# A change to a kernel

A Trainium2 kernel in raw Bass. Each change is traced through the code before it is run; then its result is given, and at the end why.

## The inputs

From the reference program:

~~~python
kernel_name = 'mk_gnn_resnorm_d4_gnn_r8_260f5a'
~~~

The reference program's inputs, by name, type and shape:

~~~text
x: float32 [1250, 512]
src: int32 [21250]
dst: int32 [21250]
edge_attr_4: float32 [21250, 4]
edge_attr_8: float32 [21250, 8]
L0_gnn_W_gat: float32 [512, 512]
L0_gnn_att_src: float32 [8, 64]
L0_gnn_att_dst: float32 [8, 64]
L0_gnn_gat_bias: float32 [512]
L0_gnn_bn_gamma: float32 [512]
L0_gnn_bn_beta: float32 [512]
L0_gnn_W_skip: float32 [512, 512]
L0_gnn_b_skip: float32 [512]
L1_gnn_W_up0: float32 [128, 128]
L1_gnn_W_up1: float32 [128, 128]
L1_gnn_W_mlp1: float32 [8, 64]
L1_gnn_W_mlp2: float32 [64, 64]
L1_gnn_W_mlp3: float32 [64, 64]
L1_gnn_W_mlp4: float32 [64, 512]
L1_gnn_W_out0: float32 [256, 128]
L1_gnn_W_out1: float32 [256, 128]
L2_gnn_W: float32 [512, 512]
L2_gnn_a: float32 [1024, 1]
L2_gnn_base_w: float32 [512, 512]
L2_gnn_spline_w: float32 [512, 512, 8]
L3_gnn_w: float32 [512, 1024]
~~~

## The kernel

This version passes the check below. Parts that the changes do not touch are left out, as marked.

~~~python
import numpy as np
import concourse.bass as bass
from concourse import mybir
from contextlib import ExitStack
N, D, E = 1250, 512, 21250
H, C = 8, 64
MUL, HID = 128, 64
NP, NB = 125, 10
KT = D // 128
EC = E // NP
GT = 4
GS = GT * 128
G = (E + NB * (GS - 1)) // GS
# ... lines 14 to 22 left out
NSPL = 8
# ... lines 24 to 35 left out
NBK = 2 * NB
NPAIR = NT // 2
WP = 4
SKIP0 = 3
NQ = 4
NDG = G // 2
# ... lines 42 to 47 stand in the diff
assert NP * NB == N and NP * EC == E and ROUNDS * SB == EC and ROUNDS % 2 == 1
class Chain:
    def __init__(self, eng, sem):
        self.eng, self.sem, self.n, self.i, self.per, self.at = eng, sem, 0, None, 0, 0
    def link(self, ins):
        ins.then_inc(self.sem, 1)
        self.at += 1
        if self.i is None:
            self.n, self.at = self.n + self.at, 0
            self.eng.wait_ge(self.sem, self.n)
        else:
            self.eng.wait_ge(self.sem, self.i * self.per + (self.n + self.at))
# ... lines 60 to 64 left out
        self.i, self.per, self.at = i, per, 0
    def leave(self, times):
        assert self.at == self.per, (self.at, self.per)
        self.n += times * self.per
        self.i, self.at = None, 0
def build(nc, a, out):
    f32, i32, u32 = mybir.dt.float32, mybir.dt.int32, mybir.dt.uint32
    f32r = mybir.dt.float32r
    i16 = mybir.dt.int16
    bf16, f16, u16 = mybir.dt.bfloat16, mybir.dt.float16, mybir.dt.uint16
    ALU = mybir.AluOpType
    ACT = mybir.ActivationFunctionType
    X = mybir.AxisListType.X
    ctx = ExitStack()
    with ctx:
        def sb(name, shape, dt=f32):
            return ctx.enter_context(nc.sbuf_tensor(name, shape, dt))
        def dram(name, shape, dt=f32):
            return nc.dram_tensor(name, shape, dt, kind="Internal").ap()
        def sem(name):
            return ctx.enter_context(nc.semaphore(name))
        recs = dram("recs", (128 * NT, RW))
        as_rows = dram("as_rows", (2 * H, N))
        uv_rows = dram("uv_rows", (2 * H, N))
        den_rows = dram("den_rows", (H, N))
# ... lines 90 to 96 stand in the diff
        cnt_s = sb("cnt_s", [NP, NB, N], u16)
        gld = sb("gld", [128, 2, TP * RW])
        gpk = sb("gpk", [1, 2, G // 2], i32)
# ... lines 100 to 108 left out
        upper = sb("upper", [128, 128])
        ones = sb("ones", [128, 192])
        iota_src = sb("iota_src", [128, N], f16)
        iota_dst = sb("iota_dst", [128, NP], f32)
# ... lines 113 to 123 stand in the diff
            words = size if dt in (f32, f32r, i32, u32) else (size + 1) // 2
            assert off + words <= ARENA
            v = arena[:shape[0], off:off + words]
            if dt != f32:
                v = v.bitcast(dt)
            if len(shape) == 3:
                v = v.rearrange("p (a b) -> p a b", a=shape[1])
            if len(shape) == 4:
                v = v.rearrange("p (a b c) -> p a b c", a=shape[1], b=shape[2])
            return v
        PS = ctx.enter_context(nc.psum_tensor("PS", [128, 8, 512], f32))
# ... lines 135 to 141 left out
        pos = nxt([NP, EC], u32)
# ... lines 143 to 145 left out
        tot, base = nxt([NP, NBK]), nxt([NP, NBK])
# ... lines 147 to 149 left out
        assert o[0] <= 12000
        b_rows = at(12000, [128, D])
        xT = at(13000, [128, KT, N])
        w_gat, w_skip = at(18000, [128, KT, D]), at(20048, [128, KT, D])
        att_d = at(22096, [128, KT, 2 * H])
        wgT = at(26000, [128, KT, D])
        h_sb = at(23120, [NP, NB, D])
        wa = sb("wa", [128, KT, 32])
        rows4 = cnt_s[:, 2:4, :].rearrange("p a n -> p (a n)").bitcast(f32)
        blk_i, dl_i = at(12520, [NP, EC], i32), at(12790, [NP, EC], i32)
        blk_e = at(12700, [NP, EC], f16)
        mask_e = cnt_s[:].rearrange("p b n -> p (b n)")[:, 0:NDB * EC].rearrange("p (b e) -> p b e", b=NDB)
        cum_e = cnt_d[:, 0:NDB * EC].bitcast(f16).rearrange("p (b e) -> p b e", b=NDB)
        val_e = at(1020, [NP, NDB, EC], u16)
        mask_k, cum_k, val_k = at(1020, [NP, NBK, EC], u16), at(2720, [NP, NBK, EC], f16), at(4420, [NP, NBK, EC], u16)
# ... lines 165 to 214 left out
        ring = at(10240, [128, 2 * GT, D])
        xT1 = at(14336, [128, KT, N])
        xup_st = at(19500, [NP, 2, D])
# ... lines 218 to 225 left out
        gidx = sb("gidx", [128, 2, TP], u32)
# ... lines 227 to 229 left out
        t2, e2 = at(15000, [NP, 2, HB * NP]), at(23000, [NP, 2, HB * NP])
        wa2 = sb("wa2", [128, KT, 32])
        rows4b = at(0, [128, N])
        w_l2, w2T = at(26976, [128, KT, D]), at(20600, [128, KT, D])
# ... lines 234 to 242 left out
        w_sp = at(12500, [128, 2, KT * D])
        basis_at = [at(o, [128, KT * HB * NP]) for o in (27000, 5000)]
        silu_at = (basis_at[0], at(7500, [128, KT * HB * NP]))
# ... lines 246 to 256 stand in the diff
        s_asb_free = sem("s_asb_free")
        s_asb_in0 = sem("s_asb_in0")
        s_asb_in1 = sem("s_asb_in1")
# ... lines 260 to 281 left out
        s_fin_ok = sem("s_fin_ok")
# ... lines 283 to 318 left out
        s_p3_ok = sem("s_p3_ok")
# ... lines 320 to 373 left out
        s_wl2_in = sem("s_wl2_in")
# ... lines 375 to 381 left out
        s_xt_cp = sem("s_xt_cp")
        s_xt_ps = sem("s_xt_ps")
# ... lines 384 to 387 left out
        s_y1_cp = sem("s_y1_cp")
        s_y1_ps = sem("s_y1_ps")
        s_y2_cp = sem("s_y2_cp")
# ... lines 391 to 396 stand in the diff
        block = ctx.enter_context(nc.Block())
        NCH = -(-NDG // DGB) * 4
        def width(blk):
# ... lines 400 to 432 left out
        def bass_row(v, p):
            return v.rearrange("(a n) -> a n", a=1).to_broadcast([p, v.shape[0]])
        @block.sync
        def _(sp):
# ... lines 437 to 440 left out
            sp.dma_start(x_sb[:, HB:, :], a["x"].rearrange("(b p) n -> p b n", p=NP)[:, HB:, :]).then_inc(s_x_in1, 16)
# ... lines 442 to 465 left out
            def load_row(h):
                sp.dma_start(as_b[:, h % 2, :], as_rows[h:h + 1, :].to_broadcast([NP, N])).then_inc(s_asb_in0, 16)
# ... lines 468 to 480 left out
            for q in range(2):
                sp.dma_start(UV[:, 1, q, :], uv_rows[1 + q * H:2 + q * H, :].to_broadcast([NP, N])).then_inc(s_uv_in1, 16)
            with sp.Fori(0, H // 2 - 1) as i:
                for par in range(2):
                    sp.wait_ge(s_uv_free, i * 2 + (par + 3))
                    for q in range(2):
                        sp.dma_start(UV[:, par, q, :], uv_rows[bass.ds(i * 2 + (par + 2 + q * H), 1), :].to_broadcast([NP, N]))\
# ... lines 488 to 495 left out
            sp.dma_start(w_l2, kview(a["L2_gnn_W"])).then_inc(s_wl2_in, 16)
            sp.dma_start(a2r[:], a["L2_gnn_a"].rearrange("(r p) k -> r (p k)", p=128)).then_inc(s_wl2_in, 16)
            def load_h3(pair, par):
                sp.dma_start(h3[:, par, :], h3_rows[bass.ds(pair, 1), :, :].rearrange("q p n -> (q p) n"))\
                  .then_inc(s_h3_in0 if par == 0 else s_h3_in1, 16)
            def load_recs(pair, par):
                sp.dma_start(gld[:, par, :], recs.rearrange("(p i t) k -> i p (t k)", i=NDG, t=TP)
                             [bass.ds(pair, 1), :, :].rearrange("i p k -> (i p) k"))\
# ... lines 504 to 510 left out
            with sp.Fori(0, G // 4 - 1) as i:
# ... lines 512 to 518 left out
            def spline_weights(q, slot):
                sp.dma_start(w_sp[:, slot, :].rearrange("p (k n) -> p k n", k=KT),
                             spl[bass.ds(q, 1), :, :, :].rearrange("q p k n -> (q p) k n"))\
                  .then_inc(s_wsp_in0 if slot == 0 else s_wsp_in1, 16)
            spline_weights(0, 1)
# ... lines 524 to 529 stand in the diff
                    spline_weights(i * 2 + (par + 2), 1 - par)
            with sp.Fori(0, NSPL // 2) as i:
                for par in range(2):
                    sp.wait_ge(s_sp_free, i * 2 + (NSPL + par + 1))
                    spline_weights(i * 2 + par, 1 - par)
            wl3 = a["w_l3T"].rearrange("(q k p) n -> q p k n", p=128, q=2)
            sp.wait_ge(s_silu_ok, 3)
            sp.wait_ge(s_sv_ok, 2 * NSPL)
            sp.dma_start(w_near, wl3[1]).then_inc(s_wl2_in, 16)
# ... lines 539 to 544 stand in the diff
            sp.wait_ge(s_out_done, 16 * NB)
        @block.gpsimd
        def _(pool):
            pool.memset(upper[:], 1.0)
            pool.memset(ident[:], 0.0)
            pool.memset(ones[:], 1.0)
# ... lines 551 to 558 left out
            for r in range(4):
                pool.memset(w64[:, r:r + 1], float(64 ** r))
            for r in range(WP):
                pool.memset(w32[:, r:r + 1], float(32 ** r))
            pool.memset(gidx[:], 0).then_inc(s_const0, 1)
            pool.iota(iota_src[:], pattern=[[1, N]], base=0, channel_multiplier=0, allow_small_or_imprecise_dtypes=True)
            pool.iota(iota_dst[:], pattern=[[1, NP]], base=0, channel_multiplier=0, allow_small_or_imprecise_dtypes=True)
# ... lines 566 to 571 stand in the diff
            pool.affine_select(out=ident[:], in_=ident[:], compare_op=ALU.not_equal, fill=1.0, base=0,
                               pattern=[[-1, 128]], channel_multiplier=1).then_inc(s_consts, 1)
            pool.wait_ge(s_recs_clear, 16 * NQ)
            pool.wait_ge(s_rec_ok, 1)
            for c in range(EC):
                j, sent = c // SB, s_scattered0 if (c // SB) % 2 == 0 else s_scattered1
                if c % SB == 0 and j >= 2:
                    pool.wait_ge(sent, 16 * SB * (j // 2))
                    pool.nop(nofuse=True)
                pool.indirect_dma_start(out=recs, out_offset=bass.IndirectOffsetOnAxis(pos[:, c:c + 1], 0),
                                        in_=rec[:, c, :], in_offset=None).then_inc(sent, 16)
            for h in range(HROWS + 2, H):
                pool.wait_ge(s_asb_free, h + 1)
                pool.nop(nofuse=True)
                pool.dma_start(as_b[:, h % 2, :], as_rows[h:h + 1, :].to_broadcast([NP, N]))\
# ... lines 587 to 589 left out
            with pool.Fori(0, H // 2 - 1) as i:
                pool.wait_ge(s_head_free, i * 2 + 4)
                pool.nop(nofuse=True)
                for q in range(2):
                    pool.dma_start(den_rows[bass.ds(i * 2 + q, 1), :], drow[q * C:q * C + 1, :]).then_inc(s_den_io, 16)
                pool.wait_ge(s_den_io, i * 96 + 32)
                pool.nop(nofuse=True)
                pool.dma_start(dcol[:], den_rows[bass.ds(i * 2, 2), :].rearrange("h (p j) -> p h j", p=NP)).then_inc(s_den_io, 16)
                pool.wait_ge(s_rrow_ok, i + 1)
                pool.nop(nofuse=True)
                pool.dma_start(rec_rows[bass.ds(i * 2, 2), :].rearrange("h (p j) -> p h j", p=NP), rcol[:]).then_inc(s_den_io, 16)
                pool.wait_ge(s_den_io, i * 96 + 64)
                pool.wait_ge(s_norm_ok, i + 1)
                pool.nop(nofuse=True)
                for q in range(2):
                    pool.dma_start(rrow[q * C:(q + 1) * C, :], rec_rows[bass.ds(i * 2 + q, 1), :].to_broadcast([C, N]))\
                        .then_inc(s_den_io, 16)
            pool.wait_ge(s_head_free, H + 1)
            pool.nop(nofuse=True)
            pool.dma_start(den_rows[H - 2:H - 1, :], drow[0:1, :]).then_inc(s_den_io, 16)
            pool.wait_ge(s_den_io, DEN_IO + 16)
            pool.nop(nofuse=True)
            pool.dma_start(dcol[:, 0, :], den_rows[H - 2:H - 1, :].rearrange("h (p j) -> p (h j)", p=NP)).then_inc(s_den_io, 16)
            pool.wait_ge(s_rrow_ok, H // 2)
            pool.nop(nofuse=True)
# ... lines 615 to 617 left out
            pool.nop(nofuse=True)
            pool.dma_start(rrow[0:C, :], rec_rows[H - 2:H - 1, :].to_broadcast([C, N])).then_inc(s_den_io, 16)
            pool.wait_ge(s_pv_done, WR + H * NB)
            pool.memset(acc, 0.0).then_inc(s_acc_zero, 1)
            with pool.Fori(0, G // 4) as i:
                for par in range(2):
                    pool.wait_ge(s_gld_in0 if par == 0 else s_gld_in1, i * 16 + 16)
                    pool.nop(nofuse=True)
                    g3 = gld[:, par, :]
                    pool.wait_ge(s_sel_ok, i * (2 * TP) + (TP * par + TP))
                    pool.nop(nofuse=True)
                    pool.tensor_copy(gidx[:, par, :], g3.bitcast(u32).rearrange("p (t k) -> p t k", k=RW)[:, :, R_SRCI])
# ... lines 630 to 634 left out
                    pool.nop(nofuse=True)
                    for m in range(TP):
                        if m % 2 == 0:
                            pool.wait_ge(s_prod_ok, i * (2 * TP) + (TP * par + m + 2))
                            pool.nop(nofuse=True)
                        pool.indirect_dma_start(out=ring[:, m, :], out_offset=None, in_=xup,
# ... lines 641 to 648 stand in the diff
            def uv_transposes(src, nr, done, b0):
                for b in range(NB):
                    ins = t.transpose(PS[:nr, b0 + b // 4, (b % 4) * NP:(b % 4 + 1) * NP], src[:, b, 0:nr], ident[:NP, :NP])
# ... lines 652 to 654 left out
            t.matmul(PS[:NP, 1, 0:NDB], upper[:NP, :NP], tot_e[:], start=True, stop=True)
            t.matmul(PS[:, 1, 64:64 + NDB], ones[:NP, 0:128], tot_e[:], start=True, stop=True).then_inc(s_order_ps, 1)
            def count_order():
                pe.wait_ge(s_tot_ok, 2)
                t.matmul(PS[:NP, 0, 0:NBK], upper[:NP, :NP], tot, start=True, stop=True)
                t.matmul(PS[:, 0, 32:32 + NBK], ones[:NP, 0:128], tot, start=True, stop=True).then_inc(s_order_ps, 1)
# ... lines 661 to 669 left out
            def x_block(b):
                if b % HB == 0:
# ... lines 672 to 723 left out
            t.matmul(PS[:NBK, 3, 8:9], gbase[0:1, :], ones[0:1, 0:1], start=True, stop=True).then_inc(s_gc_ps, 1)
# ... lines 725 to 935 left out
            for b in range(NB + 3):
                if b == 5:
                    pe.wait_ge(s_wl2_in, 32)
# ... lines 939 to 1056 left out
            for hf in range(2):
                pe.wait_ge(s_uv2_in, 6 + 4 * (hf + 1))
                for k in range(NB):
                    pe.wait_ge(s_p2_ok, hf * NB + k + 1)
                    for f in range(2):
                        ins = agg_part(x_feat(k, f), 4 * hf + 2 * f, k, hf * HB * NP, (hf + 1) * HB * NP)
                        if k == NB - 1:
                            ins.then_inc(s_l2_agg, 1)
            def column_sums():
                pe.wait_ge(s_l2_cp, 4)
                pe.wait_ge(s_psum_ok, NB - 1)
                for q in range(3):
                    n0, n1 = q * 512, min(N, (q + 1) * 512)
                    ins = t.matmul(PS[:, 5 + q, 0:n1 - n0], ones[:NP, 0:128], Psum[:, n0:n1], start=True, stop=True)
# ... lines 1071 to 1081 left out
            def spline_product(half, b, k, lhs, w, first):
                return t.matmul(PS[:NP, y2_bank(half, b), :], lhs[:, (k * HB + b) * NP:(k * HB + b + 1) * NP],
                                w[:, k * D:(k + 1) * D], start=(first and k == 0), stop=False, skip_group_check=True)
            def spline_step(half, i, par):
                slot = 1 - par
                pe.wait_ge(s_wsp_in0 if slot == 0 else s_wsp_in1, i * 16 + 16 * (4 * half + 1))
                pe.wait_ge(s_basis_ok, i * 2 + (NSPL * half + par + 1))
                for b in range(HB):
# ... lines 1090 to 1092 left out
            pe.wait_ge(s_wl2_in, 48)
            pe.wait_ge(s_silu_ok, 1)
            for k in range(KT):
                if k == KT - 1:
                    pe.wait_ge(s_silu_ok, 2)
                for b in range(HB):
                    ins = spline_product(0, b, k, silu_at[0], base_w, True)
            ins.then_inc(s_sp_free, 1)
            with pe.Fori(0, NSPL // 2) as i:
                for par in range(2):
                    spline_step(0, i, par)
            pe.wait_ge(s_silu_ok, 3)
            for b in range(HB):
                if b == 3:
# ... lines 1107 to 1115 stand in the diff
                    pe.wait_ge(s_xt_cp, 3 * NB + b - 1)
                for k in range(KT):
                    ins = t.transpose(PS[:, 1 + b % 2, k * 128:k * 128 + NP], x_sb[:, b, k * 128:(k + 1) * 128], ident[:NP, :NP])
# ... lines 1119 to 1151 stand in the diff
            act.dma_start(x_sb[:, 0:HB, :], a["x"].rearrange("(b p) n -> p b n", p=NP)[:, 0:HB, :]).then_inc(s_x_in, 16)
            act.dma_start(w_gat, kview(a["L0_gnn_W_gat"])).then_inc(s_w0_in, 16)
            def ln_sqrt(layer, b):
                act.wait_ge(s_ln_var, (layer - 1) * NB + b + 1)
                A(rstd[:, b:b + 1], mv[:, b, 1:2], ACT.Sqrt, bias=epsc[:NP, :]).then_inc(s_ln_sd, 1)
            def evac_T(dst, done, copied, banks, n0, layer, then):
                if layer:
                    ln_sqrt(layer, 0)
                for b in range(NB):
                    if layer and b + 1 < NB:
                        ln_sqrt(layer, b + 1)
                    act.wait_ge(done, n0 + b + 1)
                    A(dst[:, :, b * NP:(b + 1) * NP],
                      PS[:, banks[b % 2], :].rearrange("p (k n) -> p k n", k=KT)[:, :, 0:NP], ACT.Copy).then_inc(copied, 1)
# ... lines 1166 to 1169 left out
            def evac_uv(dst, nr, b0, ok, done):
                act.wait_ge(done, 1)
                for q in range(3):
                    n0, n1 = q * 4 * NP, min(N, (q + 1) * 4 * NP)
                    ins = A(dst[:, n0:n1], PS[:nr, b0 + q, 0:n1 - n0], ACT.Copy)
                ins.then_inc(ok, 1)
            def scale_lanes(j):
# ... lines 1177 to 1179 left out
                for n in range(SB):
                    r, e, c = (j % SBUFS) * PR + n // 2, n % 2, j * SB + n
                    ins = A(lane_dl[:, r, :, e], lane_oh[:, r, :, e], ACT.Copy, scale=dl1[:, c:c + 1])
                ins.then_inc(s_lane_cp, 1)
            def gat_out(b):
                act.wait_ge(s_h_ps, b + 1)
                A(h_sb[:, b, :], PS[:NP, 6 + b % 2, :], ACT.Copy).then_inc(s_h_cp, 1)
            def w_transposed(c):
                act.wait_ge(s_wt_ps, c + 1)
                A(wgT[:, c, :], PS[:, 2 + c % 2, :], ACT.Copy).then_inc(s_wa_cp, 1)
            for b in range(NB):
                act.wait_ge(s_xt_ps, b + 1)
                A(xT[:, :, b * NP:(b + 1) * NP],
                  PS[:, 4 + b % 2, :].rearrange("p (k n) -> p k n", k=KT)[:, :, 0:NP], ACT.Copy).then_inc(s_xt_cp, 1)
            for b in range(HB):
# ... lines 1195 to 1199 left out
            A(wa[:, :, 0:2 * H], PS[:, 2, 0:KT * 2 * H].rearrange("p (k n) -> p k n", k=KT), ACT.Copy).then_inc(s_wa_cp, 1)
            for b in range(HB, NB - 2):
                gat_out(b)
            def quad_out(q, bank):
                n0, n1 = q * 512, min(N, (q + 1) * 512)
                act.wait_ge(s_r4_ps, q + 1)
                A(rows4[:, n0:n1], PS[:NP, bank, 0:n1 - n0], ACT.Copy).then_inc(s_r4_cp, 1)
            def rows_out(q):
                n0, n1 = q * 512, min(N, (q + 1) * 512)
                act.wait_ge(s_rows_ps, q + 1)
                A(rows16[:, n0:n1], PS[:2 * H, 2 + q % 2, 0:n1 - n0], ACT.Copy).then_inc(s_rows_cp, 1)
# ... lines 1211 to 1224 left out
            def counts_out(n):
# ... lines 1226 to 1229 left out
                A(cnt_ev[:, n % 3, :], psv, ACT.Copy).then_inc(s_cnt_left, 1)
            def skip_out(b):
                act.wait_ge(s_skip_ps, b + 1)
                A(x_sb[:, b, :], PS[:NP, 6 + b % 2, :], ACT.Copy).then_inc(s_skip_cp, 1)
            for n in range(NPAIR):
                counts_out(n)
                if n == 1:
                    act.wait_ge(s_cols_ps, 1)
                    A(sc[:].rearrange("p b n -> p (b n)"), PS[:NP, 6, 0:NB * 2 * H], ACT.Copy).then_inc(s_cols_cp, 1)
# ... lines 1239 to 1241 left out
            def cast_counts(b):
                if b >= 2:
                    act.wait_ge(s_cntt_ps, 3 * (b - 1))
                A(cnt_f[:, b % 2, :], cd[:, b, :], ACT.Copy).then_inc(s_cntf_ok, 1)
            act.wait_ge(s_cnt_flushed, NPAIR)
            cast_counts(0)
            for b in range(NB):
                if b + 1 < NB:
                    cast_counts(b + 1)
                for q in range(3):
                    u, j0, j1 = 3 * b + q, 4 * q, min(NB, 4 * q + 4)
                    act.wait_ge(s_cntt_ps, u + 1)
                    A(cnt_s[:, j0:j1, b * NP:(b + 1) * NP],
                      PS[:NP, 6 + u % 2, 0:(j1 - j0) * NP].rearrange("p (j n) -> p j n", n=NP), ACT.Copy).then_inc(s_cnts_cp, 1)
# ... lines 1256 to 1262 left out
            def feat_in(blk):
# ... lines 1264 to 1267 left out
                A(fT[:, blk % 2, 0:w], PS[:, 0, 0:w], ACT.Copy).then_inc(s_ft_cp, 1)
# ... lines 1269 to 1297 left out
            def rows_in(dst, n):
                for q in range(2):
                    for c in range(3):
                        n0, n1 = c * 4 * NP, min(N, (c + 1) * 4 * NP)
                        act.wait_ge(s_uvt2_ps, n + 3 * q + c + 1)
                        A(dst[:, q, n0:n1], PS[:NP, 3 * q + c, 0:n1 - n0], ACT.Copy).then_inc(s_uv2_in, 1)
# ... lines 1304 to 1358 left out
            def xup_out(b):
# ... lines 1360 to 1362 left out
                A(xup_st[:, b % 2, :], PS[:NP, 2 + b % 2, :], ACT.Copy, scale=float(MUL) ** -0.5).then_inc(s_xup_cp, 1)
                if b == 3:
                    act.wait_ge(s_wt_ps, KT + 2)
                    A(a2[:].rearrange("p q t -> p (q t)"), PS[:, 1, 0:2 * KT], ACT.Copy).then_inc(s_wa_cp, 1)
                if 4 <= b < 4 + KT:
                    act.wait_ge(s_wt_ps, KT + (b - 4) + 3)
                    A(w2T[:, b - 4, :], PS[:, b % 2, :], ACT.Copy).then_inc(s_wa_cp, 1)
            evac_T(xT1, s_xt_ps, s_xt_cp, (4, 5), NB, 1, xup_out)
            act.wait_ge(s_wt_ps, 2 * KT + 3)
            A(wa2[:, :, 0:2], PS[:, 5, 0:KT * 2].rearrange("p (k n) -> p k n", k=KT), ACT.Copy).then_inc(s_wa_cp, 1)
            act.wait_ge(s_w1_in, 16 * 6)
            A(w_o0[:, 1, :], w_o0[:, 1, :], ACT.Copy, scale=3.0 ** -0.5).then_inc(s_wo_ok, 1)
# ... lines 1375 to 1387 left out
            def x2_in(b):
                act.wait_ge(s_xt_ps, 2 * NB + b + 1)
                A(xT2[:, :, b * NP:(b + 1) * NP],
                  PS[:, 6 + b % 2, :].rearrange("p (k n) -> p k n", k=KT)[:, :, 0:NP], ACT.Copy).then_inc(s_xt_cp, 1)
            m5 = msgT.rearrange("p (h j) (b n) -> p h j b n", h=2, n=DB)
            def msg_in(b):
                for h in range(2):
                    act.wait_ge(s_mt_ps, 2 * b + h + 1)
                    A(m5[:, h, :, 4 * b:4 * b + 4, :].rearrange("p j b n -> p b j n"),
                      PS[:, 2 * (b % 2) + h, :].rearrange("p (b j n) -> p b j n", b=4, n=DB), ACT.Copy).then_inc(s_mt_cp, 1)
# ... lines 1398 to 1406 left out
            for q in range(3):
                n0, n1 = q * 512, min(N, (q + 1) * 512)
                act.wait_ge(s_r4_ps, 4 + q)
                A(rows4b[:, n0:n1], PS[:, q, 0:n1 - n0], ACT.Copy).then_inc(s_r4_cp, 1)
            for q in range(3):
                n0, n1 = q * 512, min(N, (q + 1) * 512)
                act.wait_ge(s_st_ps, q + 1)
                A(st_b[:, n0:n1], PS[:NP, 3 + q, 0:n1 - n0], ACT.Copy).then_inc(s_st_ok, 1)
            act.wait_ge(s_cols_ps, 2)
            A(sc[:, :, 0:2], PS[:NP, 6, 0:NB * 2].rearrange("p (b n) -> p b n", n=2), ACT.Copy).then_inc(s_cols_cp, 1)
            HW = HB * NP
            def half_rows(hf):
                for q in range(2):
                    for c in range(2):
                        n0, n1 = hf * HW + c * 4 * NP, hf * HW + min(HB, 4 * (c + 1)) * NP
                        act.wait_ge(s_uvt2_ps, 6 + 4 * hf + 2 * q + c + 1)
                        A(UV2[:, q, n0:n1], PS[:NP, 4 * hf + 2 * q + c, 0:n1 - n0], ACT.Copy).then_inc(s_uv2_in, 1)
# ... lines 1424 to 1431 left out
            for hf in range(2):
                for f in range(2):
                    b0 = 4 * hf + 2 * f
                    act.wait_ge(s_l2_agg, 2 * hf + f + 1)
                    A(aggT[:, f, hf * HW:(hf + 1) * HW], PS[:, b0:b0 + 2, :].rearrange("p a n -> p (a n)")[:, 0:HW], ACT.Copy)\
                        .then_inc(s_l2_cp, 1)
            act.wait_ge(s_l2_agg, 6)
            A(aggT[:, 2, :], PS[:, 0:3, :].rearrange("p a n -> p (a n)")[:, 0:N], ACT.Copy).then_inc(s_l2_cp, 1)
            def as3(v):
                return v.rearrange("p (k n) -> p k n", k=KT)
            for half in range(2):
# ... lines 1443 to 1451 left out
                with act.Fori(0, NSPL // 2) as i:
                    for par in range(2):
                        act.wait_ge(s_cslot_ok, i * 2 + (8 * half + par + 1))
                        A(as3(sv), av, ACT.Abs, scale=KAPPA / STEP, bias=cslot[:, par:par + 1]).then_inc(s_sv_ok, 1)
                        act.wait_ge(s_sa_ok, i * 4 + (16 * half + 2 * par + 1))
                        A(sa2, sa, ACT.Square).then_inc(s_sq2_ok, 1)
                        act.wait_ge(s_sa_ok, i * 4 + (16 * half + 2 * par + 2))
# ... lines 1459 to 1465 stand in the diff
                  PS[:, 1 + b % 2, :].rearrange("p (k n) -> p k n", k=KT)[:, :, 0:NP], ACT.Copy).then_inc(s_xt_cp, 1)
            for b in range(HB):
# ... lines 1468 to 1478 stand in the diff
        def _(dve):
            v = nc.vector
            ch = Chain(dve, s_dve_chain)
# ... lines 1482 to 1488 left out
            link(v.tensor_scalar(dl_i, dsti, DB - 1, None, ALU.bitwise_and))
            link(v.tensor_copy(blk_e, blk_i))
            for b in range(NDB):
                ins = v.tensor_scalar(mask_e[:, b, :], blk_e, float(b), None, ALU.is_equal)
# ... lines 1493 to 1496 left out
            v.tensor_tensor(tot_e[:, 1:NDB], cum_e[:, 1:NDB, EC - 1], cum_e[:, 0:NDB - 1, EC - 1], ALU.subtract).then_inc(s_tot_ok, 1)
# ... lines 1498 to 1509 left out
            link(v.tensor_tensor_scan(gend_e[:], ones[:, :NDB], ngf_e[:], 0.0, ALU.mult, ALU.add))
            link(v.tensor_tensor(gbase_e[:], gend_e[:], ngf_e[:], ALU.subtract))
            link(v.tensor_scalar(ngf_e[:], gbase_e[:], 128.0, -1.0, ALU.mult, ALU.add))
            link(v.tensor_tensor(ngf_e[:NP, 1:NDB], ngf_e[:NP, 1:NDB], cum_e[:, 0:NDB - 1, EC - 1], ALU.subtract))
            v.tensor_tensor(base_e[:], PS[:NP, 1, 0:NDB], ngf_e[:NP], ALU.add).then_inc(s_order_cp, 1)
            dve.wait_ge(s_order_cp, 1)
            link(v.tensor_copy(pair_e[:], base_e[:].unsqueeze(2).to_broadcast([NP, NDB, 2])))
# ... lines 1517 to 1519 left out
            link(v.tensor_tensor(as_pairs(val_s), as_pairs(cum_e), pair_e[:].unsqueeze(2).to_broadcast([NP, NDB, EC // 2, 2]),
# ... lines 1521 to 1548 left out
            v.tensor_tensor(tot[:, 1:NBK], cum_k[:, 1:NBK, EC - 1], cum_k[:, 0:NBK - 1, EC - 1], ALU.subtract).then_inc(s_tot_ok, 1)
# ... lines 1550 to 1557 left out
            v.tensor_tensor(base, PS[:NP, 0, 0:NBK], ngf[:NP], ALU.add).then_inc(s_order_cp, 1)
# ... lines 1559 to 1575 left out
            for j in range(ROUNDS):
# ... lines 1577 to 1584 left out
                v.tensor_tensor(lane_oh[:, rs], numbers(128), of_pairs(lane_f, 128), ALU.is_equal).then_inc(s_lane_ok, 1)
# ... lines 1586 to 1607 left out
            v.tensor_scalar(gblk[:], PS[0:1, 7, G:G + NPAIR // WP], -float(1 + 32 + 32 ** 2 + 32 ** 3), None, ALU.add).then_inc(s_gc_cp, 1)
# ... lines 1609 to 1613 left out
            def dst_onehots(w):
                if w >= 2:
                    dve.wait_ge(s_cnt_ps, WP * (w - 1))
                v.tensor_tensor(oh_dst[:, w % 2 * WP:(w % 2 + 1) * WP],
                                iota2[:, 0:2 * NP].rearrange("p (c t) -> p c t", t=2).unsqueeze(1).to_broadcast([128, WP, NP, 2]),
                                srt_d[:, 2 * WP * w:2 * WP * (w + 1)].rearrange("p (a t) -> p a t", t=2).unsqueeze(2)
                                .to_broadcast([128, WP, NP, 2]), ALU.is_equal).then_inc(s_oha_ok, 1)
# ... lines 1621 to 1784 left out
            def layernorm(layer, add, had=0):
                n0 = (layer - 1) * NB
                for b in range(NB + 1):
# ... lines 1788 to 1790 left out
                    if b >= 1:
                        dve.wait_ge(s_ln_sd, n0 + b)
                        link(v.reciprocal(rstd[:, b - 1:b], rstd[:, b - 1:b]))
                        v.tensor_scalar(x_sb[:, b - 1, :], x_sb[:, b - 1, :], mv[:, b - 1, 0:1], rstd[:, b - 1:b],
                                        ALU.subtract, ALU.mult).then_inc(s_x_ok, 1)
# ... lines 1796 to 1812 left out
            def products(m, par, n, n_pair, n_gath):
# ... lines 1814 to 1816 left out
                if m % 4 == 0:
                    dve.wait_ge(s_sel_ok, n + (2 * TP - 4))
                    dl = gslot[:, par, :].rearrange("p (t k) -> p t k", k=RW)[:, m:m + 4, R_DL:R_DL + 1]
                    v.tensor_tensor(eq4[:, m // 4, :].rearrange("p (t n) -> p t n", t=4),
                                    iota_dst[:, 0:DB].unsqueeze(1).to_broadcast([128, 4, DB]),
                                    dl.to_broadcast([128, 4, DB]), ALU.is_equal).then_inc(s_eq_ok, 1)
# ... lines 1823 to 1828 left out
                v.tensor_tensor(pr[:, :, 1:4, :], w[:, 1:4:2, :].unsqueeze(2).to_broadcast([128, 2, 3, MUL]),
                                xg[:, 1:4, :].unsqueeze(1).to_broadcast([128, 2, 3, MUL]), ALU.mult).then_inc(s_prod_ok, 1)
# ... lines 1831 to 1893 left out
            for u in range(2 * NB + 1):
# ... lines 1895 to 1899 left out
                if u >= 1:
                    k, cols = (u - 1) % NB, slice((u - 1) // NB * HW, ((u - 1) // NB + 1) * HW)
# ... lines 1902 to 1905 left out
            link(v.tensor_reduce(deg[:], cd, X, ALU.add))
# ... lines 1907 to 1916 left out
            for half in range(2):
                cols = slice(half * HB * NP, (half + 1) * HB * NP)
# ... lines 1919 to 1921 left out
            def basis_step(half, i, par):
                slot = 1 - par
                v.tensor_copy(cslot[:, par:par + 1], cen[:, bass.ds(i * 2 + par, 1)]).then_inc(s_cslot_ok, 1)
                dve.wait_ge(s_sv_ok, i * 2 + (8 * half + par + 1))
                v.tensor_scalar(sa, sv, 2 * KAPPA, 2 * KAPPA, ALU.min, ALU.subtract).then_inc(s_sa_ok, 1)
                v.tensor_scalar(sbb, sv, KAPPA, KAPPA, ALU.min, ALU.subtract).then_inc(s_sa_ok, 1)
# ... lines 1928 to 1932 left out
                v.scalar_tensor_tensor(basis_at[slot], sb2, 4.0, sa2, ALU.mult, ALU.subtract).then_inc(s_basis_ok, 1)
            def add3(b):
                v.tensor_tensor(x_sb[:, b, :], x_sb[:, b, :], PS[:NP, y2_bank(b // HB, b % HB), :], ALU.add).then_inc(s_y2_cp, 1)
            def scale3(b):
                dve.wait_ge(s_ln_sd, 2 * NB + b + 1)
                link(v.reciprocal(rstd[:, b:b + 1], rstd[:, b:b + 1]))
                v.tensor_scalar(x_sb[:, b, :], x_sb[:, b, :], mv[:, b, 0:1], rstd[:, b:b + 1],
                                ALU.subtract, ALU.mult).then_inc(s_x_ok, 1)
            with dve.Fori(0, NSPL // 2) as i:
                ch.enter(i, 4)
                for par in range(2):
                    basis_step(0, i, par)
            ch.leave(NSPL // 2)
# ... lines 1946 to 1951 stand in the diff
                            add3(b)
            dve.wait_ge(s_y2_cp, HB)
            for b in range(HB + 1):
                if b < HB:
# ... lines 1956 to 1961 stand in the diff
                    add3(b)
                    dve.wait_ge(s_y2_cp, b + 1)
                    ln_stats(b)
# ... lines 1965 to 1977 stand in the diff
            layernorm(4, add4)
_INS = ("x", "src", "dst", "edge_attr_4", "edge_attr_8", "L0_gnn_W_gat", "L0_gnn_att_src", "L0_gnn_att_dst",
        "L0_gnn_gat_bias", "L0_gnn_bn_gamma", "L0_gnn_bn_beta", "L0_gnn_W_skip", "L0_gnn_b_skip",
        "L1_gnn_W_up0", "L1_gnn_W_up1", "L1_gnn_W_mlp1", "L1_gnn_W_mlp2", "L1_gnn_W_mlp3", "L1_gnn_W_mlp4",
        "L1_gnn_W_out0", "L1_gnn_W_out1", "L2_gnn_W", "L2_gnn_a")
def kernel(**inputs):
# ... lines 1984 to 2000 left out
    out = nc.dram_tensor("out", (N, D), _mybir.dt.float32, kind="ExternalOutput").ap()
# ... lines 2002 to 2004 left out
~~~

## The check

Each version is built for the chip and then run in the instruction-level simulator with its race detector on. The run must end, and the outputs must be finite and agree with the reference within bounds. A version can fail by a data race, a semaphore race, a deadlock, NaN or inf, wrong values, a read of memory that it has not written, or a refusal by the build. The simulator fills memory that was never written with NaN and refuses most reads of bytes that still belong to an earlier tile. The race detector takes semaphore waits and drains, with what follows from them, as order. Queue order serves between TensorE's matmuls and transposes, except in the row-tile case below; on another engine it does not order a compute instruction's write after an earlier compute instruction's read, whatever the distance. It also counts as data races, when nothing orders them, two engines on one PSUM bank and 32-partition quadrant, reads included; two matmuls from different row tiles of one tiling mode into one bank and quadrant; and two Pool instructions in which different Q7 cores both read or both write the same 16 partitions, the cores being counted from each operand's start partition. A wait on an engine's compute instruction covers its earlier compute instructions. Most reads of SBUF or PSUM bytes last written under another tensor's name are refused, padding included.

## Change 1, to the kernel above

~~~diff
--- before.py
+++ after.py
@@ -42,6 +42,11 @@
 DGB = 4
 NSM = 17
 AHEAD = 3
+EXACT = 4096
+MAXBIG = 8
+ZB = (3, 4, 5, 6, 7, 0)
+SB4 = (1, 2, 7, 6)
+assert E // (EXACT + 1) <= MAXBIG
 assert NB % WR == 0 and G % 4 == 0
 HB = NB // 2
 assert E + NDB * 127 <= NT * 128 and G % 4 == 0
@@ -90,7 +95,10 @@
         rec_rows = dram("rec_rows", (H, N))
         h3_rows = dram("h3_rows", (G // 2, 128, GS))
         xup = dram("xup", (N, D))
+        cnt_rows = dram("cnt_rows", (N, N), u16)
+        z_rows = dram("z_rows", (2 * N, D))
         x_sb = sb("x_sb", [NP, NB, D])
+        cnt_at = -(-nc.sbuf_base // 32) * 32
         cnt_all = sb("cnt_d", [128, NB * SPAN], u16)
         cnt_d = cnt_all[:NP, :]
         base_w = cnt_all[:, 0:2 * KT * D].bitcast(f32)
@@ -113,11 +121,18 @@
         gblk = sb("gblk", [1, NPAIR // WP], i32)
         w32, gcol_k = sb("w32", [NBK, WP]), sb("gcol_k", [NBK, 1])
         epsc = sb("epsc", [128, 1])
+        outdeg, big, keep = (sb(name, [NP, NB]) for name in ("outdeg", "big", "keep"))
+        btot, bend, bslot = (sb(name, [NP, NB]) for name in ("btot", "bend", "bslot"))
+        bsel, bnode = sb("bsel", [NP, NB, MAXBIG]), sb("bnode", [NP, NB, MAXBIG])
+        blist, bred = sb("blist", [NP, 2, 128]), sb("bred", [NP, 2, MAXBIG])
+        node_no = sb("node_no", [NP, NB])
+        bidx_c, bidx_z, bvalid = sb("bidx_c", [128, 1], u32), sb("bidx_z", [128, 1], u32), sb("bvalid", [128, 1])
         mv = sb("mv", [NP, NB, 2])
         bst = sb("bst", [NP, NB, 6])
         rstd = sb("rstd", [NP, NB])
         deg = sb("deg", [NP, NB])
         ARENA = 29550
+        arena_at = -(-nc.sbuf_base // 32) * 32
         arena = sb("arena", [128, ARENA])
         def at(off, shape, dt=f32):
             size = int(np.prod(shape[1:]))
@@ -246,11 +261,17 @@
         sv, sa, sbb, sa2, sb2 = (at(o, [128, KT * HB * NP]) for o in (10000, 0, 2500, 21600, 24100))
         cen = sb("cen", [128, NSPL])
         cslot = sb("cslot", [128, 2])
-        w_near, w_self = at(16600, [128, KT, D]), at(0, [128, KT, D])
-        cnt50 = at(4100, [NP, NB, N])
-        z_sb = at(18700, [NP, NB, D])
-        fin = at(2100, [NP, 2, D])
-        xT3 = at(24000, [128, KT, N])
+        w_self = at(0, [128, KT, D])
+        w_near = at(16848, [128, KT, D])
+        cnt50 = nc.alloc_sbuf_tensor_at("cnt50", [128, NB, N], f32r, offset=arena_at + 4 * 4328)
+        z_hi = nc.alloc_sbuf_tensor_at("z_hi", [128, NB, D], f32r, offset=arena_at + 4 * 18896)
+        z_lo = nc.alloc_sbuf_tensor_at("z_lo", [128, NB, D], f32r, offset=cnt_at)
+        big_z = nc.alloc_sbuf_tensor_at("big_z", [128, D], f32r, offset=cnt_at + 4 * NB * D)
+        big_cnt = nc.alloc_sbuf_tensor_at("big_cnt", [128, N], f32r, offset=arena_at + 4 * 3072)
+        big_row = cnt_all[:, 2 * (NB + 1) * D:2 * (NB + 1) * D + N]
+        big_zrow = at(29020, [128, D])
+        fin = at(2048, [NP, 2, D])
+        xT3 = at(24016, [128, KT, N])
         s_acc_done = sem("s_acc_done")
         s_acc_zero = sem("s_acc_zero")
         s_aggT_ok = sem("s_aggT_ok")
@@ -391,6 +412,12 @@
         s_y3_cp = sem("s_y3_cp")
         s_y3_ps = sem("s_y3_ps")
         s_z_cp = sem("s_z_cp")
+        s_zlo_ok = sem("s_zlo_ok")
+        s_big_ok = sem("s_big_ok")
+        s_big_ps = sem("s_big_ps")
+        s_cntrow_out = sem("s_cntrow_out")
+        s_zrow_out = sem("s_zrow_out")
+        s_bigrow_in = sem("s_bigrow_in")
         s_z_ps = sem("s_z_ps")
         s_gath = [sem(f"s_gath{k}") for k in range(2 * GT)]
         s_h3_out = [s_h3_out0, s_h3_out1, s_h3_out2, s_h3_out3]
@@ -524,6 +551,7 @@
             sp.wait_ge(s_psum_ok, NB)
             sp.dma_start(base_w.rearrange("p (k n) -> p k n", k=KT), kview(a["base_wT"])).then_inc(s_wl2_in, 16)
             spline_weights(1, 0)
+            sp.dma_start(cnt_rows.rearrange("(b p) n -> p b n", p=NP), cnt_s[:]).then_inc(s_cntrow_out, 16)
             with sp.Fori(0, NSPL // 2 - 1) as i:
                 for par in range(2):
                     sp.wait_ge(s_sp_free, i * 2 + (par + 3))
@@ -539,6 +567,11 @@
             sp.wait_ge(s_basis_ok, 2 * NSPL)
             sp.wait_ge(s_wl2_in, 64)
             sp.dma_start(w_self, wl3[0]).then_inc(s_wl2_in, 16)
+            for b in range(NB):
+                sp.wait_ge(s_z_cp, b + 1)
+                sp.dma_start(z_rows[b * NP:(b + 1) * NP, :], z_hi[:NP, b, :].bitcast(f32)).then_inc(s_zrow_out, 16)
+                sp.wait_ge(s_zlo_ok, b + 1)
+                sp.dma_start(z_rows[N + b * NP:N + (b + 1) * NP, :], z_lo[:NP, b, :].bitcast(f32)).then_inc(s_zrow_out, 16)
             for b in range(NB):
                 sp.wait_ge(s_x_ok, 3 * NB + b + 1)
                 sp.dma_start(out[b * NP:(b + 1) * NP, :], x_sb[:, b, :]).then_inc(s_out_done, 16)
@@ -566,6 +599,7 @@
             pool.iota(iota2[:].rearrange("p (c t) -> p c t", t=2), pattern=[[1, NT], [0, 2]], base=0, channel_multiplier=0,
                       allow_small_or_imprecise_dtypes=True)
             pool.iota(cen[:], pattern=[[1, NSPL]], base=0, channel_multiplier=0, allow_small_or_imprecise_dtypes=True)
+            pool.iota(node_no[:], pattern=[[NP, NB]], base=0, channel_multiplier=1, allow_small_or_imprecise_dtypes=True)
             pool.wait_ge(s_const0, 1)
             pool.affine_select(out=upper[:], in_=upper[:], compare_op=ALU.is_gt, fill=0.0, base=0,
                                pattern=[[1, 128]], channel_multiplier=-1)
@@ -641,8 +675,18 @@
                                                 in_offset=bass.IndirectOffsetOnAxis(gidx[:, par, m:m + 1], 0))\
                             .then_inc(s_gath[m], 16)
             pool.wait_ge(s_sp_free, 2 + 2 * NSPL)
+            pool.wait_ge(s_big_ok, 1)
             for k in range(NB):
-                pool.tensor_copy(cnt50[:, k, :], cnt_s[:, k, :]).then_inc(s_p3_ok, 1)
+                pool.tensor_scalar(cnt50[:NP, k, :], cnt_s[:, k, :], keep[:, k:k + 1], None, ALU.mult).then_inc(s_p3_ok, 1)
+            pool.wait_ge(s_big_ok, 3)
+            pool.wait_ge(s_cntrow_out, 16)
+            pool.nop(nofuse=True)
+            pool.indirect_dma_start(out=big_row, out_offset=None, in_=cnt_rows,
+                                    in_offset=bass.IndirectOffsetOnAxis(bidx_c[:, 0:1], 0)).then_inc(s_bigrow_in, 16)
+            pool.wait_ge(s_zrow_out, 16 * 2 * NB)
+            pool.nop(nofuse=True)
+            pool.indirect_dma_start(out=big_zrow, out_offset=None, in_=z_rows,
+                                    in_offset=bass.IndirectOffsetOnAxis(bidx_z[:, 0:1], 0)).then_inc(s_bigrow_in, 16)
         @block.tensor
         def _(pe):
             t = nc.tensor
@@ -1107,9 +1151,13 @@
                     pe.wait_ge(s_y2_cp, 2)
                 for k in range(KT):
                     spline_product(1, b, k, silu_at[1], base_w, True)
-            with pe.Fori(0, NSPL // 2) as i:
+            for i in range(NSPL // 2):
                 for par in range(2):
                     spline_step(1, i, par)
+                    if 2 * i + par == NSPL - 2:
+                        pe.wait_ge(s_big_ok, 1)
+                        t.matmul(PS[:NP, 0, 0:NB], upper[:NP, :NP], big[:], start=True, stop=True)
+                        t.matmul(PS[:NP, 0, 16:16 + NB], ones[:NP, 0:NP], big[:], start=True, stop=True).then_inc(s_big_ps, 1)
             def x3_transposes(b):
                 pe.wait_ge(s_x_ok, 2 * NB + b + 1)
                 if b >= 2:
@@ -1119,33 +1167,54 @@
                 ins.then_inc(s_xt_ps, 1)
             x3_transposes(0)
             x3_transposes(1)
+            pe.wait_ge(s_big_ok, 2)
+            for q in range(2):
+                ins = t.matmul(PS[:, 0, 32 + q:33 + q], blist[:, q, :], ones[:NP, 0:1],
+                               start=True, stop=True)
+            ins.then_inc(s_big_ps, 1)
             for c in range(NB):
                 pe.wait_ge(s_xt_cp, 3 * NB + c + 1)
                 if c == 0:
                     pe.wait_ge(s_wl2_in, 64)
-                if c == 1:
-                    pe.wait_ge(s_y2_cp, HB + 1)
-                if c >= 2:
-                    pe.wait_ge(s_z_cp, c - 1)
+                if c < HB:
+                    pe.wait_ge(s_y2_cp, HB + c + 1)
+                if c == HB:
+                    pe.wait_ge(s_big_ok, 3)
+                if c >= len(ZB):
+                    pe.wait_ge(s_zlo_ok, c - len(ZB) + 1)
                 for k in range(KT):
-                    ins = t.matmul(PS[:NP, 3 * (c % 2), :], xT3[:, k, c * NP:(c + 1) * NP], w_near[:, k, :],
+                    ins = t.matmul(PS[:NP, ZB[c % len(ZB)], :], xT3[:, k, c * NP:(c + 1) * NP], w_near[:, k, :],
                                    start=(k == 0), stop=(k == KT - 1))
                 ins.then_inc(s_z_ps, 1)
                 if c + 2 < NB:
                     x3_transposes(c + 2)
-            pe.wait_ge(s_z_cp, NB)
-            pe.wait_ge(s_wl2_in, 80)
-            for b in range(NB):
+            def self_part(b):
+                if b >= len(SB4):
+                    pe.wait_ge(s_y3_cp, b - len(SB4) + 1)
+                for k in range(KT):
+                    t.matmul(PS[:NP, SB4[b % len(SB4)], :], xT3[:, k, b * NP:(b + 1) * NP], w_self[:, k, :],
+                             start=(k == 0), stop=(k == KT - 1))
+            def near_part(b):
                 if b >= 2:
                     pe.wait_ge(s_y3_cp, b - 1)
-                for k in range(KT):
-                    t.matmul(PS[:NP, 4 + b % 2, :], xT3[:, k, b * NP:(b + 1) * NP], w_self[:, k, :], start=(k == 0), stop=(k == KT - 1))
                 for k in range(NB):
                     if b == 0:
                         pe.wait_ge(s_p3_ok, k + 1)
-                    ins = t.matmul(PS[:NP, b % 2, :], cnt50[:, k, b * NP:(b + 1) * NP], z_sb[:, k, :],
-                                   start=(k == 0), stop=(k == NB - 1))
-                ins.then_inc(s_y3_ps, 1)
+                    for z, first in ((z_hi, k == 0), (z_lo, False)):
+                        t.matmul(PS[:NP, 3 * (b % 2), :], cnt50[:NP, k, b * NP:(b + 1) * NP], z[:NP, k, :], start=first, stop=False)
+                if b == 0:
+                    pe.wait_ge(s_big_ok, 4)
+                    pe.wait_ge(s_z_cp, NB + 1)
+                t.matmul(PS[:NP, 3 * (b % 2), :], big_cnt[:, b * NP:(b + 1) * NP], big_z[:], start=False, stop=True).then_inc(s_y3_ps, 1)
+            pe.wait_ge(s_wl2_in, 80)
+            pe.wait_ge(s_zlo_ok, HB + 1)
+            for b in range(len(SB4) - 1):
+                self_part(b)
+            pe.wait_ge(s_zlo_ok, NB)
+            for b in range(NB):
+                near_part(b)
+                if b + len(SB4) - 1 < NB:
+                    self_part(b + len(SB4) - 1)
         @block.scalar
         def _(act):
             A = nc.scalar.activation
@@ -1459,7 +1528,7 @@
                         A(sb2, sbb, ACT.Square).then_inc(s_sq2_ok, 1)
             def z_out(b):
                 act.wait_ge(s_z_ps, b + 1)
-                A(z_sb[:, b, :], PS[:NP, 3 * (b % 2), :], ACT.Copy).then_inc(s_z_cp, 1)
+                A(z_hi[:NP, b, :], PS[:NP, ZB[b % len(ZB)], :], ACT.Copy).then_inc(s_z_cp, 1)
             def x3_in(b):
                 act.wait_ge(s_xt_ps, 3 * NB + b + 1)
                 A(xT3[:, :, b * NP:(b + 1) * NP],
@@ -1468,11 +1537,13 @@
                 ln_sqrt(3, b)
             for b in range(NB):
                 x3_in(b)
-                if b < HB:
-                    ln_sqrt(3, HB + b)
+                for c in ((HB,), (HB + 1, HB + 2), (HB + 3, HB + 4))[b] if b < 3 else ():
+                    ln_sqrt(3, c)
                 if b >= 1:
                     z_out(b - 1)
             z_out(NB - 1)
+            act.wait_ge(s_bigrow_in, 32)
+            A(big_z[:], big_zrow, ACT.Copy).then_inc(s_z_cp, 1)
             for b in range(NB):
                 ln_sqrt(4, b)
         @block.vector
@@ -1946,6 +2017,14 @@
             for i in range(NSPL // 2):
                 for par in range(2):
                     basis_step(1, i, par)
+                    n = 2 * i + par
+                    if 1 <= n <= HB:
+                        ks = slice(2 * (n - 1), 2 * n)
+                        ins = v.tensor_reduce(outdeg[:, ks], cnt_s[:, ks, :], X, ALU.add)
+                        if n == HB:
+                            link(ins)
+                            v.tensor_scalar(keep[:], outdeg[:], float(EXACT), None, ALU.is_le)
+                            v.tensor_scalar(big[:], outdeg[:], float(EXACT), None, ALU.is_gt).then_inc(s_big_ok, 1)
                     if i == 0 and par == 0:
                         dve.wait_ge(s_sp_free, NSPL + 2)
                         for b in range(HB):
@@ -1956,6 +2035,38 @@
                     ln_stats(b)
                 if b >= 1:
                     scale3(b - 1)
+            def list_big():
+                dve.wait_ge(s_big_ps, 1)
+                v.memset(blist[:], 0.0)
+                link(v.tensor_copy(btot[:], PS[:NP, 0, 16:16 + NB]))
+                link(v.tensor_tensor_scan(bend[:], ones[:NP, :NB], btot[:], 0.0, ALU.mult, ALU.add))
+                link(v.tensor_tensor(bslot[:], bend[:], btot[:], ALU.subtract))
+                link(v.tensor_tensor(bslot[:], bslot[:], PS[:NP, 0, 0:NB], ALU.add))
+                link(v.tensor_tensor(bsel[:], bslot[:].unsqueeze(2).to_broadcast([NP, NB, MAXBIG]),
+                                     iota_dst[:NP, 0:MAXBIG].unsqueeze(1).to_broadcast([NP, NB, MAXBIG]), ALU.is_equal))
+                link(v.tensor_tensor(bsel[:], bsel[:], big[:].unsqueeze(2).to_broadcast([NP, NB, MAXBIG]), ALU.mult))
+                link(v.tensor_tensor(bnode[:], bsel[:], node_no[:].unsqueeze(2).to_broadcast([NP, NB, MAXBIG]), ALU.mult))
+                v.tensor_reduce(bred[:, 0, :], bnode[:].rearrange("p k r -> p r k"), X, ALU.add)
+                link(v.tensor_reduce(bred[:, 1, :], bsel[:].rearrange("p k r -> p r k"), X, ALU.add))
+                v.tensor_copy(blist[:].rearrange("p q (g r) -> p q g r", g=4)[:, :, :, 0:MAXBIG],
+                              bred[:].unsqueeze(2).to_broadcast([NP, 2, 4, MAXBIG])).then_inc(s_big_ok, 1)
+            def index_big():
+                dve.wait_ge(s_big_ps, 2)
+                v.tensor_copy(bidx_c[:], PS[:, 0, 32:33])
+                for g in range(4):
+                    r = slice(32 * g, 32 * g + 32)
+                    v.tensor_scalar(bidx_z[r], PS[r, 0, 32:33], float(N * (g % 2)), None, ALU.add)
+                v.tensor_copy(bvalid[:], PS[:, 0, 33:34]).then_inc(s_big_ok, 1)
+            def rows_big():
+                dve.wait_ge(s_bigrow_in, 16)
+                dve.wait_ge(s_big_ok, 3)
+                v.tensor_scalar(big_row[0:64], big_row[0:64], 0x7F80, None, ALU.bitwise_and)
+                link(v.tensor_scalar(big_row[64:128], big_row[64:128], 0x7F, None, ALU.bitwise_and))
+                v.tensor_scalar(big_cnt[:], big_row, bvalid[:], None, ALU.mult).then_inc(s_big_ok, 1)
+            def z_low(b):
+                dve.wait_ge(s_z_cp, b + 1)
+                v.tensor_tensor(z_lo[:NP, b, :], PS[:NP, ZB[b % len(ZB)], :], z_hi[:NP, b, :], ALU.subtract).then_inc(s_zlo_ok, 1)
+            list_big()
             dve.wait_ge(s_sp_free, 2 * NSPL + 2)
             for b in range(HB, NB + 1):
                 if b < NB:
@@ -1965,13 +2076,18 @@
                 if b > HB:
                     scale3(b - 1)
             dve.wait_ge(s_x_ok, 3 * NB)
+            index_big()
             link(v.tensor_scalar(deg[:], deg[:], 1.0, None, ALU.max))
             link(v.reciprocal(deg[:], deg[:]))
+            for b in range(NB):
+                z_low(b)
+                if b == HB:
+                    rows_big()
             def add4(b):
                 dve.wait_ge(s_y3_ps, b + 1)
-                v.tensor_scalar(fin[:, b % 2, :], PS[:NP, b % 2, :], deg[:, b:b + 1], None, ALU.mult).then_inc(s_fin_ok, 1)
+                v.tensor_scalar(fin[:, b % 2, :], PS[:NP, 3 * (b % 2), :], deg[:, b:b + 1], None, ALU.mult).then_inc(s_fin_ok, 1)
                 dve.wait_ge(s_fin_ok, 2 * b + 1)
-                v.tensor_tensor(fin[:, b % 2, :], fin[:, b % 2, :], PS[:NP, 4 + b % 2, :], ALU.add).then_inc(s_fin_ok, 1)
+                v.tensor_tensor(fin[:, b % 2, :], fin[:, b % 2, :], PS[:NP, SB4[b % len(SB4)], :], ALU.add).then_inc(s_fin_ok, 1)
                 dve.wait_ge(s_fin_ok, 2 * b + 2)
                 v.scalar_tensor_tensor(x_sb[:, b, :], fin[:, b % 2, :], 0.0, x_sb[:, b, :], ALU.max, ALU.add).then_inc(s_y3_cp, 1)
                 dve.wait_ge(s_y3_cp, b + 1)
~~~

### Trace

1. Hunks in order.
- Constants `EXACT`, `MAXBIG`, `ZB`, `SB4`, and an assert.
- DRAM `cnt_rows` and `z_rows`; `cnt_at`.
- Small SBUF tensors, among them `blist`, `bidx_c`, `bidx_z`, `bvalid`; `arena_at`.
- Arena map redone; `cnt50`, `z_hi`, `z_lo`, `big_z`, `big_cnt` become placed f32r tensors, while `big_row` and `big_zrow` are views.
- Six semaphores.
- SP: dumps of `cnt_s`, `z_hi`, `z_lo`.
- Pool: `node_no`, scaled `cnt50`, two gathers.
- PE: half-1 spline loop unrolled with two bank-0 matmuls; z over six banks; the self and near products rearranged.
- ACT: `z_out` target, moved `ln_sqrt`, `big_z` copy.
- DVE: degrees, `list_big`, `index_big`, `rows_big`, `z_low`, new banks in `add4`.

2. Arena words. `w_self` 0..2048, `fin` 2048..3072, `big_cnt` 3072..4322, `cnt50` 4328..16828, `w_near` 16848..18896, `z_hi` 18896..24016, `xT3` 24016..29016, `big_zrow` 29020..29532, with `ARENA` 29550. Does padding under a different name reach a neighbour? `cnt50` has 50000 bytes; rounded up to 32 that is 50016, ending at word 16832, below 16848. `big_cnt` has 5000 bytes, rounded to 5024, ending at 4328 exactly. Offsets 17312, 75584 and 12288 bytes are multiples of 32. No overlap.

3. The `cnt_d` bytes: `z_lo` takes 20480 bytes and `big_z` 2048 more, ending at 22528, which is u16 index 11264. `big_row` starts at `2 * (NB + 1) * D` = 11264 and ends at 12514. `cnt_all` holds 10·SPAN; SPAN's line is left out, so the upper bound stays open (1252 or more is needed). That `nc.sbuf_base` is the current top also rests on the builder.

4. Old readers of the reused words. `cnt50` covers `sbb`, `basis_at[1]`, the second silu buffer, `sv` and `w_sp`. Pool has `pool.wait_ge(s_sp_free, 2 + 2 * NSPL)`, 18, so every spline product has finished, and with it the basis that fed it. `z_hi` covers the top of `sa2`; ACT writes it only after `s_z_ps`, and PE waited for `s_basis_ok` 16 earlier. `z_lo` overwrites `base_w`, last read by PE in half 1 before the spline steps; `z_low` waits for `s_z_cp`, which follows. `w_self` waits for `s_basis_ok` 16, and `w_near` for `s_silu_ok` 3 and `s_sv_ok` 16. The orders are transitive through waits.

5. Degrees: n runs 0..7; n = 1..5 reduce blocks 0:2 through 8:10. At n = 5 `link(ins)` waits on the last reduction, which covers the earlier ones. `keep` and `big` follow, and `s_big_ok` becomes 1. Is the u16 sum safe? The output `outdeg` is fp32. Pool reads `keep` after `s_big_ok` 1, carried by the later `big` instruction.

6. Bank 0 at spline step 6. Who last read it? `y2_bank` is left out. The old z used bank 0 with no half-1 wait, so bank 0 belongs at most to half 0. Half-0 `add3` ran at DVE n = 0, before the n = 5 increment that PE awaits. Two `start=True` matmuls share the bank, columns 0:10 and 16:26; per the Trainium skill's PSUM page `first_mm` clears bits and not data, and neither group accumulates further. DVE reaches n = 5 before PE needs it at step 6, so there is no cycle.

7. `list_big`: `upper` is strict, so columns 0:10 hold exclusive partition counts and 16:26 block totals. The scan minus `btot` gives an exclusive base. Each dependent op is linked; the memset of `blist` is covered by later links before the partial copy. Columns 32g+0..7 are filled and the rest are zero. PE waits for `s_big_ok` 2, then writes PS[:, 0, 32:34] on all 128 partitions. `index_big` waits for `s_big_ps` 2, so every row of `bidx_c`, `bidx_z` and `bvalid` is written. Unused slots index row 0 with `bvalid` 0; row N for odd g is also in range.

8. Arithmetic of big rows: groups 0 and 1 use count & 0x7F80 with z high and z low; groups 2 and 3 use count & 0x7F with z high and z low. Counts reach at most 21250, below 32768. The four products sum to count·z. `E // 4097` = 5, at most 8.

9. Z pipeline. c = 0..4 use banks 3..7 and wait for `s_y2_cp` 6..10; c = 5 uses bank 0 after `s_big_ok` 3, when `index_big` has read it; c = 6 uses bank 3 after `s_zlo_ok` 1; c = 9 uses bank 6 after `s_zlo_ok` 4. The old wait for HB+1 on bank 3 agrees with half-1 block 0 being there. The full y2 map is unseen, but the five ascending waits fit 3+b. `z_out(b)` and `z_low(b)` share a bank, separated by `s_z_cp`; neighbouring blocks use other banks. `z_low` takes one PSUM input and one SBUF input, which is legal.

10. Could ACT and DVE lock? ACT does `x3_in(0)`, sqrt 5, `x3_in(1)`, sqrt 6 and 7, `z_out(0)`, `x3_in(2)`, sqrt 8 and 9. DVE does stats 5, stats 6, scale 5, stats 7, scale 6, stats 8. Scale 5 needs sqrt 5, which precedes `x3_in(1)`; scale 6 needs sqrt 6, issued before sqrt 7 and after `x3_in(1)`, whose transposes precede the z loop. Stats 8 needs scale 6 only; stats 9 needs scale 7, with sqrt 7 done. z for c = 0 needs add 5, already reached. `x3_in(2)` needs z for c = 0 to be issued. No cycle.

11. Does `s_bigrow_in` 16 admit the wrong gather? The second gather waits for `s_zrow_out` 320, which needs `s_zlo_ok` 10, and `z_low(9)` comes after `rows_big` on DVE. So only the first can meet 16. `rows_big` runs after `z_low(5)`; z for c = 5 does not depend on it. `big_z` waits for 32, after both gathers. `s_zrow_out` is consumed only at its total.

12. Self and near parts. The first three self products go to banks 1, 2, 7 after `s_zlo_ok` 6; bank 7's z was c = 4, and banks 1 and 2 were evacuated by `x3_in`, covered by `s_xt_cp` 40. DVE is then in banks 3..6. Bank 6 is first used by `self_part(3)`, after `s_zlo_ok` 10. Middle trip: `near_part(4)` waits for `s_y3_cp` 3, so `add4(2)` has left bank 0; `self_part(7)` waits for `s_y3_cp` 4, freeing bank 6. Last trip: `near_part(9)` uses bank 3 after 8. `s_y3_ps` for b follows `self_part(b)` on PE. At b = 0 `s_zlo_ok` 10, `s_p3_ok`, `s_big_ok` 4 and `s_z_cp` 11 cover every operand. Only the first matmul starts the bank's group.

13. Remaining items. Whether an f32r write rounds as the split assumes is simulator behaviour; with high and low parts the error stays small if it does. New SBUF is about 2.3 KB; the total cannot be formed. Pool's compute operands are all SBUF and start at partition 0.

14. No fault follows from the printed lines. The riskiest access is the bank-0 sharing by list, index and z, closed by `if c == HB: pe.wait_ge(s_big_ok, 3)`. Residual risk lies in the unseen SPAN, the unseen y2 map, `nc.sbuf_base` and the space total. The forecast is a pass.

Verdict before the run: it passes the check (chance of passing: 77 in 100).

### Result

The version passed the check. It also gave the right result on a Trainium2 chip.

## Why change 1 passed

A near version failed with a data race:

~~~text
PsumBankConflict: PSUM bank conflict (core 0): Activation READ(PS) and the earlier PE WRITE(PS) both use PSUM bank 2, partitions 0-31, and nothing orders them: the earlier instruction is PE instruction #4324 and engine Activation is only synchronized with PE instructions through #4322.
Prior Instruction I-4481 :  PE Matmult out=[dt.float32@PS_set+1150:[[4096, 128], [1, 1]]] in=[dt.float32@ones_set:[[192, 125], [1, 1]], dt.float32@blist_set+128:[[256, 125], [1, 128]]] start_tensor_calc=True stop_tensor_calc=True tile_size=(128, 128) tile_position=(0, 0)  update:S[s_big_ps]++1
[cut]
~~~

From that version to this one (the hunks that bear on the fault; 5 others are left out):

~~~diff
--- before.py
+++ after.py
@@ -45,6 +45,6 @@
 EXACT = 4096
 MAXBIG = 8
-ZB = (0, 3, 4, 5, 6, 7)
-SB4 = (1, 2, 6, 7)
+ZB = (3, 4, 5, 6, 7, 0)
+SB4 = (1, 2, 7, 6)
 assert E // (EXACT + 1) <= MAXBIG
 assert NB % WR == 0 and G % 4 == 0
@@ -1169,5 +1170,5 @@
             pe.wait_ge(s_big_ok, 2)
             for q in range(2):
-                ins = t.matmul(PS[:, 2, 125 + q:126 + q], blist[:, q, :], ones[:NP, 0:1],
+                ins = t.matmul(PS[:, 0, 32 + q:33 + q], blist[:, q, :], ones[:NP, 0:1],
                                start=True, stop=True)
             ins.then_inc(s_big_ps, 1)
@@ -1176,6 +1177,8 @@
                 if c == 0:
                     pe.wait_ge(s_wl2_in, 64)
-                if 1 <= c < len(ZB):
-                    pe.wait_ge(s_y2_cp, HB + c)
+                if c < HB:
+                    pe.wait_ge(s_y2_cp, HB + c + 1)
+                if c == HB:
+                    pe.wait_ge(s_big_ok, 3)
                 if c >= len(ZB):
                     pe.wait_ge(s_zlo_ok, c - len(ZB) + 1)
@@ -1184,6 +1187,4 @@
                                    start=(k == 0), stop=(k == KT - 1))
                 ins.then_inc(s_z_ps, 1)
-                if c == 1:
-                    pe.wait_ge(s_big_ok, 3)
                 if c + 2 < NB:
                     x3_transposes(c + 2)
@@ -2052,11 +2053,11 @@
             def index_big():
                 dve.wait_ge(s_big_ps, 2)
-                v.tensor_copy(bidx_c[:], PS[:, 2, 125:126])
+                v.tensor_copy(bidx_c[:], PS[:, 0, 32:33])
                 for g in range(4):
                     r = slice(32 * g, 32 * g + 32)
-                    v.tensor_scalar(bidx_z[r], PS[r, 2, 125:126], float(N * (g % 2)), None, ALU.add)
-                v.tensor_copy(bvalid[:], PS[:, 2, 126:127]).then_inc(s_big_ok, 1)
+                    v.tensor_scalar(bidx_z[r], PS[r, 0, 32:33], float(N * (g % 2)), None, ALU.add)
+                v.tensor_copy(bvalid[:], PS[:, 0, 33:34]).then_inc(s_big_ok, 1)
             def rows_big():
-                dve.wait_ge(s_cntrow_io, 32)
+                dve.wait_ge(s_bigrow_in, 16)
                 dve.wait_ge(s_big_ok, 3)
                 v.tensor_scalar(big_row[0:64], big_row[0:64], 0x7F80, None, ALU.bitwise_and)
~~~

The place that could most easily break is the one-column product of `blist`, issued by PE right after `x3_transposes(1)`. Transposes alternate between banks 1 and 2, so after block 1 ACT is released to read bank 2 by `s_xt_ps`, and nothing makes PE wait for that read before this product.

The near version wrote `PS[:, 2, 125 + q:126 + q]` there. The message names Matmult I-4481 at `PS_set+1150`, which is 2·512 + 126, the q = 1 product, against an Activation read of bank 2 synchronised only through #4322. The reader is likely `x3_in(1)`. Its `pe.wait_ge(s_big_ok, 3)` at c == 1 comes after the write and orders only later PE work, such as the transposes of block 3.

Here the product goes to `PS[:, 0, 32 + q:33 + q]`. Since the count products were written there, only DVE has read bank 0, in `list_big`, and `pe.wait_ge(s_big_ok, 2)` covers it. `ZB` starts at 3, so z reaches bank 0 only at c = 5, behind `if c == HB: pe.wait_ge(s_big_ok, 3)`, after `index_big` has read it. The first z in each of banks 3 to 7 waits on `s_y2_cp`.

The deciding rule is the Trainium skill's PSUM page: two engines may not touch one bank and 32-partition quadrant unordered, even in disjoint columns. The message applies it.

The trace in hindsight. The forecast was right. Steps 6, 7 and 9 decided it: bank 0 passes from the count products to the list products to z, behind `s_big_ok` 2 and 3. The trace did not ask whether ACT's transpose reads could meet the list product, though its bank-0 argument leaves none there.

Step 4 is false in "`z_hi` covers the top of `sa2`": `z_hi` is 18896..24016 and `sa2` is 21600..24100, so all but its last 84 words are covered; the order cited there still holds. Step 4 is also false in saying that `cnt50` covers `sbb`: `sbb` is 2500..5000 and `cnt50` starts at 4328, so only its last 672 words are covered; the wait for `s_sp_free` 18 orders them all the same.

Steps 3, 6, 9 and 13 rested on left-out lines or a guess: `SPAN`, `y2_bank`, `nc.sbuf_base`, f32r rounding, the space total. The pass settles build, space and the bank map in the simulator, and the chip gave the right result.

To carry over. When a small product is put into spare columns of a PSUM bank, list every engine that may still be reading that bank at the point of issue. Per the PSUM page disjoint columns do not separate them; a wait placed after the write does not help.
